# A change to a kernel

A Trainium2 kernel in Tile for eight cores. Each change is traced through the code before it is run; then its result is given, and at the end why.

## The inputs

From the reference program:

~~~python
kernel_name = 'mk_adaln_d1_jaxref_r4_4d9074'
~~~

The reference program's inputs, by name, type and shape, before any split over the cores:

~~~text
L0_attn_x: bfloat16 [4, 1024, 256]
L0_attn_Wq: bfloat16 [256, 256]
L0_attn_Wv: bfloat16 [256, 256]
L0_attn_Wo: bfloat16 [256, 256]
L0_attn_Wg: bfloat16 [256, 256]
L0_attn_beta: bfloat16 [16]
L0_attn_ln_gamma: bfloat16 [256]
L0_attn_ln_beta: bfloat16 [256]
L0_ffn_Wg: bfloat16 [256, 8]
L0_ffn_bg: bfloat16 [8]
L0_ffn_W1: bfloat16 [8, 256, 1024]
L0_ffn_b1: bfloat16 [8, 1024]
L0_ffn_W2: bfloat16 [8, 1024, 256]
L0_ffn_b2: bfloat16 [8, 256]
L0_c: bfloat16 [4, 256]
L0_wmod: bfloat16 [256, 1536]
~~~

## The kernel

This version passes the check below. Parts that the changes do not touch are left out, as marked.

~~~python
import numpy as np
import concourse.bass as bass
from concourse import mybir
from concourse.kernels.custom_comms.operand import get_peer_info
from concourse.libnrt import PhysicalAddress, logical_to_physical_core_id
BF = mybir.dt.bfloat16
F32 = mybir.dt.float32
I32 = mybir.dt.int32
U32 = mybir.dt.uint32
I16 = mybir.dt.int16
ALU = mybir.AluOpType
ACT = mybir.ActivationFunctionType
AX = mybir.AxisListType
D = 256
NT = 4
E = 8
FF = 1024
N0 = 160
NR = N0 - 128
BS = 64
NOV = 3
NBX = 12
W = E * N0
BIG = 512.0
CAP = 1229.0
GROUPS = [list(range(8))]
PIECES = ((0,), (1,), (2,), (3,))
def _rank_pa(arm, r):
    phys = logical_to_physical_core_id(arm.logical - arm.logical % 8 + r, arm.node_id_4)
    return PhysicalAddress.from_phys(phys, node_id=arm.node_id_4)
def input_shard_spec():
    return {
        "L0_attn_x": (("core_a", "core_b"), None, None),
        "L0_c": (("core_a", "core_b"), None),
    }
# ... lines 36 to 44 left out
    base = np.concatenate([ident, ut, ones, cd, co, ranku], 1).astype(ml_dtypes.bfloat16)
# ... lines 46 to 59 left out
def kernel(tc, ins, outs):
    nc = tc.nc
    V, S, G, T = nc.vector, nc.scalar, nc.gpsimd, nc.tensor
# ... lines 63 to 69 left out
    with ExitStack() as st:
        cp = st.enter_context(tc.tile_pool(name="const", bufs=1))
        wp = st.enter_context(tc.tile_pool(name="work", bufs=3))
        sta = ExitStack()
        ap = sta.enter_context(tc.tile_pool(name="att", bufs=1))
        ps = sta.enter_context(tc.tile_pool(name="ps", bufs=6, space=bass.MemoryType.PSUM))
        psm = sta.enter_context(tc.tile_pool(name="psm", bufs=1, space=bass.MemoryType.PSUM))
        cnt_i = [0]
        cur = [cp]
        def sb(shape, dt=F32, name=None, pool=None):
            pool = pool or cur[0]
            cnt_i[0] += 1
            return pool.tile(shape, dt, name=(name or "t") + str(cnt_i[0]))
        def pst(shape, dt=F32):
            cnt_i[0] += 1
            return ps.tile(shape, dt, tag="g", name="g" + str(cnt_i[0]))
        warm = sb([128, 1], F32, "warm")
        V.memset(warm[:], 0.0)
        S.activation(out=warm[:], in_=warm[:], func=ACT.Gelu_apprx_tanh)
        x_prev = sb([128, NT, D], BF, "xp")
        nc.scalar.dma_start(out=x_prev[:], in_=x_in[0, 0:512, :].rearrange("(i p) d -> p i d", p=128))
        bet16 = sb([16, 1], BF, "b16")
        nc.scalar.dma_start(out=bet16[:], in_=ins["L0_attn_beta"].rearrange("(p o) -> p o", o=1))
        ccol = sb([128, 2], BF, "cc")
        nc.scalar.dma_start(out=ccol[:], in_=ins["L0_c"][0, :].rearrange("(k p) -> p k", p=128))
        x_own = sb([128, NT, D], BF, "xo")
        nc.sync.dma_start(out=x_own[:], in_=x_in[0, bass.ds(half * 512, 512), :].rearrange("(i p) d -> p i d", p=128))
        base = sb([128, 768], BF, "base")
        nc.sync.dma_start(out=base[:], in_=base_d[:, :])
        ident, ut, ones = base[:, 0:128], base[:, 128:256], base[:, 256:384]
        cd, co = base[:, 384:512], base[:, 512:640]
        ranku = base[:, 640:768]
        cur[0] = ap
        wmod = sb([128, 2, 1536], BF, "wmod")
        wmv = ins["L0_wmod"].rearrange("(k p) d -> p k d", p=128)
        nc.sync.dma_start(out=wmod[:, :, 0:768], in_=wmv[:, :, 0:768])
        wnat = {}
        for nm in ("Wv", "Wg", "Wq"):
            wnat[nm] = sb([128, 2, D], BF, nm)
            nc.sync.dma_start(out=wnat[nm][:], in_=ins["L0_attn_" + nm].rearrange("(k p) d -> p k d", p=128))
        nc.sync.dma_start(out=wmod[:, :, 768:1536], in_=wmv[:, :, 768:1536])
        wnat["Wo"] = sb([128, 2, D], BF, "Wo")
        nc.sync.dma_start(out=wnat["Wo"][:], in_=ins["L0_attn_Wo"].rearrange("(k p) d -> p k d", p=128))
        cur[0] = cp
        betc = sb([128, 2], BF, "bc")
        bsrc = ins["L0_attn_beta"]
        for j in range(2):
            nc.gpsimd.dma_start(
                out=betc[:, j : j + 1],
                in_=bsrc[j * 8 : (j + 1) * 8].rearrange("(h o) -> h o", o=1).unsqueeze(1).to_broadcast([8, 16, 1]),
            )
        onesf = sb([128, 512], F32, "onesf")
        G.memset(onesf[:], 1.0)
        gbcol = sb([128, 2, 2], BF, "gb")
        nc.gpsimd.dma_start(out=gbcol[:, 0, :], in_=ins["L0_attn_ln_gamma"].rearrange("(k p) -> p k", p=128))
        nc.gpsimd.dma_start(out=gbcol[:, 1, :], in_=ins["L0_attn_ln_beta"].rearrange("(k p) -> p k", p=128))
        core = sb([128, 192], F32, "core")
        nc.sync.dma_start(out=core[:], in_=core_d[bass.ds(pid, 1), :, :].rearrange("o p f -> (o p) f"))
        small = core[:, 160:192]
        wr = sb([128, 2, E], BF, "wr")
        nc.gpsimd.dma_start(out=wr[:], in_=ins["L0_ffn_Wg"].rearrange("(k p) e -> p k e", p=128))
        bg = sb([128, E], BF, "bgr")
        G.memset(bg[:], 0.0)
        nc.gpsimd.dma_start(out=bg[0:1, :], in_=ins["L0_ffn_bg"].rearrange("(o e) -> o e", o=1))
        b1n = sb([64, 128], BF, "b1n")
        nc.gpsimd.dma_start(out=b1n[:], in_=ins["L0_ffn_b1"].rearrange("e (f p) -> (e f) p", p=128))
        b2 = sb([8, D], BF, "b2")
        nc.gpsimd.dma_start(out=b2[:], in_=ins["L0_ffn_b2"][:, :])
        w1 = sb([128, E, 2, FF], BF, "w1")
        w2 = sb([128, E, 8, D], BF, "w2")
        for e in range(E):
            nc.sync.dma_start(out=w1[:, e], in_=ins["L0_ffn_W1"][e].rearrange("(k p) f -> p k f", p=128))
            nc.sync.dma_start(out=w2[:, e], in_=ins["L0_ffn_W2"][e].rearrange("(k p) f -> p k f", p=128))
        iota = sb([128, N0 + BS], I16, "iota")
        G.iota(iota[:], [[1, N0 + BS]], base=int(BIG), channel_multiplier=0)
        onecol = sb([128, 1], BF, "onec")
        G.memset(onecol[:], 1.0 / 256)
        mhalf = sb([128, NT], F32, "mh")
        G.memset(mhalf[:], -0.5)
        def rstd_of(var_ap, n, eng=G, floor=False):
            ve = sb([128, n], F32, "ve")
            if floor:
                eng.tensor_scalar(out=ve[:], in0=var_ap, scalar1=0.0, scalar2=1e-5, op0=ALU.max, op1=ALU.add)
            else:
                eng.tensor_scalar(out=ve[:], in0=var_ap, scalar1=1e-5, scalar2=None, op0=ALU.add)
            r = sb([128, n], F32, "rs")
            G.tensor_tensor(out=r[:], in0=ve[:], in1=mhalf[:, 0:n], op=ALU.pow)
            return r
        def stats(xs):
            stt = sb([128, NT, 6], F32, "st")
            mv = sb([128, NT, 2], F32, "mv")
            for i in range(NT):
                V.bn_stats(out=stt[:, i, :], in_=xs[:, i, :])
                V.bn_aggr(out=mv[:, i, :], in_=stt[:, i, :])
            return mv
        def normalize(xs, mean, r):
            nmr = sb([128, NT], F32, "nmr")
            V.scalar_tensor_tensor(out=nmr[:], in0=mean, scalar=-1.0, in1=r[:], op0=ALU.mult, op1=ALU.mult)
            xn_ = sb([128, NT, D], BF, "xn")
            for i in (0, 2, 1, 3):
                if i < 2:
                    V.tensor_scalar(out=xn_[:, i, :], in0=xs[:, i, :], scalar1=r[:, i : i + 1], scalar2=nmr[:, i : i + 1], op0=ALU.mult, op1=ALU.add)
                else:
                    S.activation(out=xn_[:, i, :], in_=xs[:, i, :], func=ACT.Identity, scale=r[:, i : i + 1], bias=nmr[:, i : i + 1])
            return xn_
        def transpose_rows(xn_, scale, bias):
            hT_ = sb([128, 2, 512], BF, "hT")
            for k in range(2):
                tp_ = pst([128, 512], BF)
                for i in range(NT):
                    T.transpose(tp_[:, i * 128 : (i + 1) * 128], xn_[:, i, k * 128 : (k + 1) * 128], ident)
                if k == 0:
                    S.activation(out=hT_[:, k, :], in_=tp_[:], func=ACT.Identity, scale=scale[:, k : k + 1], bias=bias[:, k : k + 1])
                else:
                    V.tensor_scalar(out=hT_[:, k, :], in0=tp_[:], scalar1=scale[:, k : k + 1], scalar2=bias[:, k : k + 1], op0=ALU.mult, op1=ALU.add)
            return hT_
        def tanh(out, in_, scale):
            S.activation(out=out, in_=in_, func=ACT.Tanh, scale=scale)
        cur[0] = ap
        lam16 = sb([16, 1], F32, "l16")
        tanh(lam16[:], bet16[:], 0.5)
        V.tensor_scalar(out=lam16[:], in0=lam16[:], scalar1=0.5, scalar2=0.5, op0=ALU.mult, op1=ALU.add)
        pwr = sb([16, 512], BF, "pwr")
        V.memset(pwr[:, 511:512], 1.0)
        V.tensor_tensor_scan(out=pwr[:, 0:511][:, ::-1], data0=lam16[:].to_broadcast([16, 511]), data1=onesf[0:16, 1:512], initial=1.0, op0=ALU.mult, op1=ALU.mult)
        tcol = sb([128, 2], F32, "tc")
        tanh(tcol[:], ccol[:], 0.5)
        s2 = sb([128, 2], F32, "s2")
        V.scalar_tensor_tensor(out=s2[:], in0=tcol[:], scalar=1.0, in1=ccol[:], op0=ALU.add, op1=ALU.mult)
        sc = sb([128, 2], BF, "sc")
        S.activation(out=sc[:], in_=s2[:], func=ACT.Copy, scale=0.5)
        mv = stats(x_own)
        r1 = rstd_of(mv[:, :, 1], NT)
        wt_ps = pst([128, NT, 16], BF)
        for i in range(NT):
            T.transpose(wt_ps[:, i, :], pwr[:, i * 128 : (i + 1) * 128], ident[0:16, 0:16])
        mvp = stats(x_prev)
        rp = rstd_of(mvp[:, :, 1], NT)
        nmp = sb([128, NT], F32, "nmp")
        V.tensor_scalar(out=nmp[:], in0=mvp[:, :, 0], scalar1=-1.0, scalar2=None, op0=ALU.mult)
        wt = sb([128, 3, NT, 16], BF, "wt")
        S.copy(out=wt[:, 0], in_=wt_ps[:])
        xn = normalize(x_own, mv[:, :, 0], r1)
        mcol = sb([128, 12], F32, "mcol", cp)
        mc_ps = psm.tile([128, 12], F32, name="mc_ps", tag="sm")
        def modcols(blks):
            for blk in blks:
                for k in range(2):
                    T.matmul(mc_ps[:, blk : blk + 1], lhsT=wmod[:, k, blk * 128 : (blk + 1) * 128], rhs=sc[:, k : k + 1], start=(k == 0), stop=(k == 1))
            b0, b1_ = blks[0], blks[-1] + 1
            V.tensor_copy(out=mcol[:, b0:b1_], in_=mc_ps[:, b0:b1_])
        modcols(range(0, 6))
        V.tensor_scalar(out=mcol[:, 2:4], in0=mcol[:, 2:4], scalar1=1.0, scalar2=None, op0=ALU.add)
        sa, ca1 = mcol[:, 0:2], mcol[:, 2:4]
        sbt, cb1 = mcol[:, 6:8], mcol[:, 8:10]
        wT = {}
        def wtrans(nm):
            wT[nm] = sb([128, 2, D], BF, nm + "T")
            tp = pst([128, 2, D], BF)
            for k in range(2):
                for m in range(2):
                    T.transpose(tp[:, k, m * 128 : (m + 1) * 128], wnat[nm][:, m, k * 128 : (k + 1) * 128], ident)
            S.copy(out=wT[nm][:], in_=tp[:])
        wtrans("Wv")
        lamc = sb([128, 2], F32, "lamc", cp)
        tanh(lamc[:], betc[:], 0.5)
        V.tensor_scalar(out=lamc[:], in0=lamc[:], scalar1=0.5, scalar2=0.5, op0=ALU.mult, op1=ALU.add)
        V.tensor_tensor(out=wt[:, 1], in0=wt_ps[:], in1=rp[:].unsqueeze(2).to_broadcast([128, NT, 16]), op=ALU.mult)
        V.tensor_tensor(out=wt[:, 2], in0=wt[:, 1], in1=nmp[:].unsqueeze(2).to_broadcast([128, NT, 16]), op=ALU.mult)
        hT = transpose_rows(xn, ca1, sa)
        def proj(nm, j):
            o = pst([128, 512])
            for k in range(2):
                T.matmul(o[:], lhsT=wT[nm][:, k, j * 128 : (j + 1) * 128], rhs=hT[:, k, :], start=(k == 0), stop=(k == 1))
            return o
        hp_ps = psm.tile([128, 48], F32, name="hp_ps", tag="sm2")
        for k in range(2):
            for i in range(NT):
                T.matmul(hp_ps[:, k * 16 : (k + 1) * 16], lhsT=x_prev[:, i, k * 128 : (k + 1) * 128], rhs=wt[:, 1, i, :], start=(i == 0), stop=False)
            for i in range(NT):
                T.matmul(hp_ps[:, k * 16 : (k + 1) * 16], lhsT=ones, rhs=wt[:, 2, i, :], start=False, stop=(i == NT - 1))
        for i in range(NT):
            T.matmul(hp_ps[:, 32:48], lhsT=ones, rhs=wt[:, 0, i, :], start=(i == 0), stop=(i == NT - 1))
        hp = sb([128, 2, 16], BF, "hp")
        saw = sb([128, 2, 16], F32, "saw")
        for k in range(2):
            S.activation(out=saw[:, k, :], in_=hp_ps[:, 32:48], func=ACT.Copy, scale=sa[:, k : k + 1])
            V.scalar_tensor_tensor(out=hp[:, k, :], in0=hp_ps[:, k * 16 : (k + 1) * 16], scalar=ca1[:, k : k + 1], in1=saw[:, k, :], op0=ALU.mult, op1=ALU.add)
        v_ps = [proj("Wv", 0), proj("Wv", 1)]
        cv_ps = psm.tile([128, 2, 16], F32, name="cv_ps", tag="sm2")
        for j in range(2):
            for k in range(2):
                T.matmul(cv_ps[:, j, :], lhsT=wT["Wv"][:, k, j * 128 : (j + 1) * 128], rhs=hp[:, k, :], start=(k == 0), stop=(k == 1))
        carry = sb([128, 2], F32, "carry")
        cvm = sb([128, 2, 16], F32, "cvm")
        for j in range(2):
            V.scalar_tensor_tensor(out=cvm[:, j, :], in0=cv_ps[:, j, :], scalar=1.0, in1=core[:, j * 16 : (j + 1) * 16], op0=ALU.mult, op1=ALU.mult, accum_out=carry[:, j : j + 1])
        wtrans("Wq")
        wtrans("Wg")
        state = sb([128, 2, 512], BF, "state")
        y = sb([128, 2, 512], BF, "y")
        gate = sb([128, 2, 512], BF, "gate")
        qs = sb([128, 2, 512], BF, "qs")
        th = sb([128, 2, 512], BF, "th")
        for j in range(2):
            V.tensor_tensor_scan(out=state[:, j, :], data0=lamc[:, j : j + 1].to_broadcast([128, 512]), data1=v_ps[j][:], initial=carry[:, j : j + 1], op0=ALU.mult, op1=ALU.add)
            q_ps = proj("Wq", j)
            S.copy(out=qs[:, j, :], in_=q_ps[:])
            V.tensor_tensor(out=y[:, j, :], in0=state[:, j, :], in1=qs[:, j, :], op=ALU.mult)
        g_ps = [proj("Wg", 0), proj("Wg", 1)]
        for j in range(2):
            tanh(th[:, j, :], g_ps[j][:], 0.5)
        yc_ps = []
        z = sb([128, 2, 512], BF, "z")
        yc2 = sb([128, 2, 512], BF, "yc2")
        for j in range(2):
            yc = pst([128, 512])
            for k in range(2):
                T.matmul(yc[:], lhsT=(cd if k == j else co), rhs=y[:, k, :], start=(k == 0), stop=(k == 1))
            S.activation(out=yc2[:, j, :], in_=yc[:], func=ACT.Square)
            yc_ps.append(yc)
        for j in range(2):
            V.scalar_tensor_tensor(out=gate[:, j, :], in0=th[:, j, :], scalar=1.0, in1=g_ps[j][:], op0=ALU.add, op1=ALU.mult)
        for j in range(2):
            V.tensor_tensor(out=z[:, j, :], in0=gate[:, j, :], in1=yc_ps[j][:], op=ALU.mult)
        modcols(range(6, 10))
        V.tensor_scalar(out=mcol[:, 8:10], in0=mcol[:, 8:10], scalar1=1.0, scalar2=None, op0=ALU.add)
        gac = sb([128, 3, 2], F32, "gac")
        G.tensor_scalar(out=gac[:, 0, :], in0=mcol[:, 4:6], scalar1=0.0, scalar2=2.0, op0=ALU.is_ge, op1=ALU.mult)
        G.tensor_scalar(out=gac[:, 0, :], in0=gac[:, 0, :], scalar1=-1.0, scalar2=None, op0=ALU.add)
        G.tensor_tensor(out=gac[:, 1, :], in0=gac[:, 0, :], in1=mcol[:, 4:6], op=ALU.mult)
        G.tensor_scalar(out=gac[:, 1, :], in0=gac[:, 1, :], scalar1=0.25, scalar2=0.5, op0=ALU.max, op1=ALU.mult)
        G.tensor_tensor(out=gac[:, 2, :], in0=gac[:, 0, :], in1=gac[:, 1, :], op=ALU.mult)
        wos = sb([128, 2, D], BF, "wos")
        for m in range(2):
            G.tensor_scalar(out=wos[:, m, :], in0=wnat["Wo"][:, m, :], scalar1=gac[:, 2, m : m + 1], scalar2=None, op0=ALU.mult)
        wogb = sb([128, 2, 2, D], BF, "wogb")
        gbf = sb([128, 2, 2], F32, "gbf")
        G.tensor_copy(out=gbf[:], in_=gbcol[:])
        tp = pst([128, 2, D], BF)
        for k in range(2):
# ... lines 311 to 315 left out
        var_ps = psm.tile([128, NT], F32, name="var_ps", tag="sm")
        for i in range(NT):
            for k in range(2):
                T.matmul(var_ps[:, i : i + 1], lhsT=yc2[:, k, i * 128 : (i + 1) * 128], rhs=onecol[:], start=(k == 0), stop=(k == 1))
        r2 = rstd_of(var_ps[:], NT, V)
        x1 = sb([128, NT, D], F32, "x1", cp)
        xs = sb([128, 2, NT], F32, "xs")
        junk = sb([128, D], F32, "junk")
        for i in range(NT):
            cps = pst([128, D])
            T.matmul(cps[:], lhsT=ident, rhs=x_own[:, i, :], start=True, stop=False)
            for k in range(2):
                T.matmul(cps[:], lhsT=gate[:, k, i * 128 : (i + 1) * 128], rhs=wogb[:, 1, k, :], start=False, stop=(k == 1))
            csb = wp.tile([128, D], F32, name="csb", bufs=4)
            S.copy(out=csb[:], in_=cps[:])
            aps = pst([128, D])
            for k in range(2):
# ... lines 333 to 336 left out
        mean2 = sb([128, NT], F32, "mean2")
        V.tensor_scalar(out=mean2[:], in0=xs[:, 0, :], scalar1=1.0 / 256, scalar2=None, op0=ALU.mult)
        msq = sb([128, NT], F32, "msq")
        V.scalar_tensor_tensor(out=msq[:], in0=xs[:, 0, :], scalar=1.0 / 65536, in1=xs[:, 0, :], op0=ALU.mult, op1=ALU.mult)
        var2 = sb([128, NT], F32, "var2")
        V.scalar_tensor_tensor(out=var2[:], in0=xs[:, 1, :], scalar=1.0 / 256, in1=msq[:], op0=ALU.mult, op1=ALU.subtract)
        r3 = rstd_of(var2[:], NT, G, True)
        xn2 = normalize(x1, mean2[:], r3)
        h2T = transpose_rows(xn2, cb1, sbt)
        lg_ps = psm.tile([128, NT, E], F32, name="lg_ps", tag="sm")
        for i in range(NT):
            for k in range(2):
                T.matmul(lg_ps[:, i, :], lhsT=h2T[:, k, i * 128 : (i + 1) * 128], rhs=wr[:, k, :], start=(k == 0), stop=False)
            T.matmul(lg_ps[:, i, :], lhsT=ones, rhs=bg[:], start=False, stop=True)
        mx = sb([128, NT, 8], F32, "mx")
        mi = sb([128, NT, 8], U32, "mi")
        for i in range(NT):
            V.max_with_indices(out_max=mx[:, i, :], out_indices=mi[:, i, :], in_=lg_ps[:, i, :])
        oh = sb([128, NT, 2, E], BF, "oh")
        io8 = small[:, 0:8].unsqueeze(1).unsqueeze(1).to_broadcast([128, NT, 2, E])
        V.tensor_tensor(out=oh[:], in0=mi[:, :, 0:2].unsqueeze(3).to_broadcast([128, NT, 2, E]), in1=io8, op=ALU.is_equal)
        sel = sb([128, NT, E], BF, "sel")
        V.tensor_tensor(out=sel[:], in0=oh[:, :, 0, :], in1=oh[:, :, 1, :], op=ALU.add)
        re_ps = psm.tile([128, NT + 1, E], F32, name="re_ps", tag="sm2")
# ... lines 361 to 366 left out
        V.tensor_copy(out=rank[:], in_=re_ps[:])
        n8 = rank[:, NT, :]
        tot_ps = psm.tile([128, 16], F32, name="tot_ps", tag="sm")
        for i in range(NT):
            T.matmul(tot_ps[:], lhsT=ones, rhs=oh[:, i].rearrange("p k e -> p (k e)"), start=(i == 0), stop=(i == NT - 1))
        tot = sb([128, 16], F32, "tot")
        S.copy(out=tot[:], in_=tot_ps[:])
        scb = sb([128, 2, 128], BF, "scb")
        G.tensor_copy(out=scb[:], in_=sc[:].unsqueeze(2).to_broadcast([128, 2, 128]))
        mr_ps = pst([128, D])
        for k in range(2):
            T.matmul(mr_ps[:], lhsT=scb[:, k, :], rhs=wmod[:, k, 1280:1536], start=(k == 0), stop=(k == 1))
        gbx = sb([128, 3, D], F32, "gbx")
        S.copy(out=gbx[:, 0, :], in_=mr_ps[:])
        G.tensor_scalar(out=gbx[:, 1, :], in0=gbx[:, 0, :], scalar1=0.0, scalar2=2.0, op0=ALU.is_ge, op1=ALU.mult)
        G.tensor_scalar(out=gbx[:, 1, :], in0=gbx[:, 1, :], scalar1=-1.0, scalar2=None, op0=ALU.add)
        G.tensor_tensor(out=gbx[:, 2, :], in0=gbx[:, 1, :], in1=gbx[:, 0, :], op=ALU.mult)
        G.tensor_scalar(out=gbx[:, 2, :], in0=gbx[:, 2, :], scalar1=0.25, scalar2=None, op0=ALU.max)
        G.tensor_tensor(out=gbx[:, 0, :], in0=gbx[:, 2, :], in1=gbx[:, 1, :], op=ALU.mult)
        gbrow = gbx[:, 0, :]
        b1c = sb([128, E, 8], F32, "b1c")
        b1p = pst([128, 64], BF)
        T.transpose(b1p[:], b1n[:], ident[0:64, 0:64])
        S.copy(out=b1c[:].rearrange("p e f -> p (e f)"), in_=b1p[:])
        sta.close()
        pacc = st.enter_context(tc.tile_pool(name="pacc", bufs=1, space=bass.MemoryType.PSUM))
        pg = st.enter_context(tc.tile_pool(name="pg", bufs=1, space=bass.MemoryType.PSUM))
        ph = st.enter_context(tc.tile_pool(name="ph", bufs=2, space=bass.MemoryType.PSUM))
        py = st.enter_context(tc.tile_pool(name="py", bufs=2, space=bass.MemoryType.PSUM))
        pq = st.enter_context(tc.tile_pool(name="pq", bufs=1, space=bass.MemoryType.PSUM))
        xgp = st.enter_context(tc.tile_pool(name="xgp", bufs=5))
        htp = st.enter_context(tc.tile_pool(name="htp", bufs=5))
        allc = sb([8, 16], F32, "allc")
        with tc.collective(replica_groups=GROUPS, shared_outs=[allc[:]], sems=1) as cc:
            (recv,) = cc.sems
            inc_ = cc.remote_dma_broadcast_einops(allc[:], tot[0:1, :], remote_sem=recv, repeat="R p f -> S (R p) f")
            cc.wait_inc(recv, inc_, acquire=[allc[:]])
        Ps = {}
        Pr = sb([128, NT, E * NR], BF, "Pr")
        Po = sb([128, NT, (NOV + 1) * BS], BF, "Po")
        hts = {}
        hto = sb([128, 8, (NOV + 1) * BS], BF, "hto")
        def build(e):
            Ps[e] = xgp.tile([128, NT, N0], BF, name="P")
            for i in range(NT):
                eng = G if i == 3 and e > 0 else V
                eng.tensor_scalar(out=Ps[e][:, i, :], in0=iota[:, 0:N0], scalar1=rank[:, i, e : e + 1], scalar2=None, op0=ALU.is_equal)
        def gather(key, pv, n):
            gp = pg.tile([128, 2, N0], F32, name="gp")
            xg = xgp.tile([128, 2, N0], BF, name="xg")
            for k in range(2):
                for i in range(NT):
                    T.matmul(gp[:, k, 0:n], lhsT=xn2[:, i, k * 128 : (k + 1) * 128], rhs=pv(i), start=(i == 0), stop=(i == NT - 1))
                    yield
                V.tensor_scalar(out=xg[:, k, 0:n], in0=gp[:, k, 0:n], scalar1=cb1[:, k : k + 1], scalar2=sbt[:, k : k + 1], op0=ALU.mult, op1=ALU.add)
            xgs[key] = xg
        def up(xg, n, w, bias, out):
            for f in range(8):
                if f % 3 == 0:
                    h_ps = ph.tile([128, 3, N0], F32, name="h_ps")
                for k in range(2):
                    T.matmul(h_ps[:, f % 3, 0:n], lhsT=w(k, f), rhs=xg[:, k, 0:n], start=(k == 0), stop=(k == 1))
                S.activation(out=out(f), in_=h_ps[:, f % 3, 0:n], func=ACT.Gelu_apprx_tanh, bias=bias(f))
                yield
        def run(*gens):
            gens = list(gens)
            while gens:
                for g in list(gens):
                    if next(g, 0) == 0:
                        gens.remove(g)
        xgs = {}
        build(0)
        run(gather(0, lambda i: Ps[0][:, i, :], N0))
        build(1)
        nreg = [None]
        ex, inc = sb([128, E], F32, "ex"), sb([128, E], F32, "inc")
        eji = sb([128, NBX + 1], I32, "eji")
        oe = sb([128, NBX, E], F32, "oe")
        w1o = sb([128, NOV, 2, FF], BF, "w1o")
# ... lines 446 to 449 left out
        def oregs():
            cmpn = sb([128, E, 8], F32, "cmpn")
            V.tensor_tensor(out=cmpn[:], in0=n8.unsqueeze(2).to_broadcast([128, E, 8]), in1=small[:, 8:16].unsqueeze(1).to_broadcast([128, E, 8]), op=ALU.is_gt)
            nb = sb([128, E], F32, "nb")
            V.tensor_reduce(out=nb[:], in_=cmpn[:], op=ALU.add, axis=AX.X)
            V.tensor_tensor_scan(out=inc[:], data0=onesf[:, 0:8], data1=nb[:], initial=0.0, op0=ALU.mult, op1=ALU.add)
            V.tensor_tensor(out=ex[:], in0=inc[:], in1=nb[:], op=ALU.subtract)
            jio = small[:, 16 : 16 + NBX].unsqueeze(2).to_broadcast([128, NBX, E])
            le = sb([128, NBX, E], F32, "le")
            V.tensor_tensor(out=le[:], in0=inc[:].unsqueeze(1).to_broadcast([128, NBX, E]), in1=jio, op=ALU.is_le)
            ej = sb([128, NBX], F32, "ej")
            V.tensor_reduce(out=ej[:], in_=le[:], op=ALU.add, axis=AX.X)
            V.tensor_scalar(out=eji[:, 0:NBX], in0=ej[:], scalar1=7.0, scalar2=None, op0=ALU.min)
            V.tensor_copy(out=eji[:, NBX : NBX + 1], in_=inc[:, 7:8])
            V.tensor_tensor(out=oe[:], in0=ex[:].unsqueeze(1).to_broadcast([128, NBX, E]), in1=jio, op=ALU.is_le)
            V.tensor_tensor(out=oe[:], in0=oe[:], in1=le[:], op=ALU.subtract)
            for j in range(NOV):
                er = nc.sync.value_load(eji[0:1, j : j + 1], min_val=0, max_val=7)
                nc.sync.dma_start(out=w1o[:, j], in_=ins["L0_ffn_W1"][bass.ds(er, 1), :, :].rearrange("o (k p) f -> p (o k) f", p=128))
                nc.sync.dma_start(out=w2o[:, j], in_=ins["L0_ffn_W2"][bass.ds(er, 1), :, :].rearrange("o (k p) f -> p (o k) f", p=128))
            ex64 = sb([128, E], F32, "ex64")
# ... lines 471 to 473 left out
        def bsl(j):
            j = min(j, NOV)
            return slice(j * BS, (j + 1) * BS)
        def oprep(j, onehot, rows_):
            t1 = wp.tile([128, NT, E], F32, name="t1")
            V.tensor_tensor(out=t1[:], in0=rows_, in1=onehot.unsqueeze(1).to_broadcast([128, NT, E]), op=ALU.mult)
            V.tensor_reduce(out=oc[:, :, j], in_=t1[:], op=ALU.add, axis=AX.X)
            if j < NOV:
                V.tensor_scalar(out=oc[:, :, j], in0=oc[:, :, j], scalar1=-64.0 * j, scalar2=None, op0=ALU.add)
            t2 = wp.tile([128, 8, E], F32, name="t2")
            V.tensor_tensor(out=t2[:], in0=b1c[:].rearrange("p e f -> p f e"), in1=onehot.unsqueeze(1).to_broadcast([128, 8, E]), op=ALU.mult)
            V.tensor_reduce(out=b1o[:, j, :], in_=t2[:], op=ALU.add, axis=AX.X)
            for i in range(NT):
                V.tensor_scalar(out=Po[:, i, bsl(j)], in0=iota[:, N0 : N0 + BS], scalar1=oc[:, i, j : j + 1], scalar2=None, op0=ALU.is_equal)
        acc_ps = pacc.tile([128, NT, D], F32, name="acc_ps", tag="acc")
        Gt = sb([128, NT, E], BF, "Gt")
        b2g = sb([8, D], BF, "b2g")
        G.tensor_tensor(out=b2g[:], in0=b2[:], in1=gbrow[0:8, :], op=ALU.mult)
        def capacity():
# ... lines 493 to 499 left out
            cu_ps = pq.tile([128, NT + 2, 16], F32, name="cu_ps", tag="ct")
            def ohr(i):
                return oh[:, i, :, :].rearrange("p k e -> p (k e)")
# ... lines 503 to 505 left out
            T.matmul(cu_ps[:, NT, :], lhsT=core[0:8, 32:160], rhs=allc[:], start=True, stop=True)
            T.matmul(cu_ps[:, NT + 1, 0:8], lhsT=onesf[0:8, 0:128], rhs=allc[:, 0:8], start=True, stop=True)
            off = sb([128, 16], F32, "off")
            V.tensor_copy(out=off[:], in_=cu_ps[:, NT, :])
            V.tensor_tensor(out=off[:, 8:16], in0=off[:, 8:16], in1=cu_ps[:, NT + 1, 0:8], op=ALU.add)
            cu = sb([128, NT, 16], F32, "cu")
            V.tensor_tensor(out=cu[:], in0=cu_ps[:, 0:NT, :], in1=off[:].unsqueeze(1).to_broadcast([128, NT, 16]), op=ALU.add)
            pm = sb([128, NT * 2, E], F32, "pm")
            V.tensor_tensor(out=pm[:].rearrange("p (i k) e -> p i (k e)", k=2), in0=cu[:], in1=oh[:].rearrange("p i k e -> p i (k e)"), op=ALU.mult)
# ... lines 515 to 518 left out
            ohg = sb([128, NT, 2, E], F32, "ohg")
            V.tensor_tensor(out=ohg[:].rearrange("p i k e -> p (i k) e"), in0=oh[:].rearrange("p i k e -> p (i k) e"), in1=gkk[:].unsqueeze(2).to_broadcast([128, NT * 2, E]), op=ALU.mult)
            V.tensor_tensor(out=Gt[:], in0=ohg[:, :, 0, :], in1=ohg[:, :, 1, :], op=ALU.add)
            gT_ps = pq.tile([8, 512], BF, name="gT_ps", tag="ct")
            for i in range(NT):
                T.transpose(gT_ps[:, i * 128 : (i + 1) * 128], Gt[:, i, :], ident)
            gT = sb([8, 512], BF, "gT")
            V.tensor_copy(out=gT[:], in_=gT_ps[:])
            for i in range(NT):
                T.matmul(acc_ps[:, i, :], lhsT=gT[:, i * 128 : (i + 1) * 128], rhs=b2g[:], start=(i % 2 == 0), stop=False, skip_group_check=True)
        def ctile(pv, n, out):
            ct_ps = pq.tile([128, 512], BF, name="ct_ps", tag="ct")
            for i in range(NT):
                T.transpose(ct_ps[0:n, i * 128 : (i + 1) * 128], pv(i), ident)
                if i % 2:
                    yield
            ct = wp.tile([128, 512], BF, name="ct")
            V.tensor_copy(out=ct[0:n, :], in_=ct_ps[0:n, :])
            out.append(ct)
        def combine(ct, n, y):
            for i in range(NT):
                T.matmul(acc_ps[:, i, :], lhsT=ct[0:n, i * 128 : (i + 1) * 128], rhs=y[0:n, :], start=False, stop=False, skip_group_check=True)
                yield
        def main_down(e):
            o = []
            yield from ctile(lambda i: Ps[e][:, i, 0:128], 128, o)
            yp = py.tile([128, 264], F32, name="yp")
            for i in range(NT):
                T.matmul(yp[:, 256:257], lhsT=Ps[e][:, i, 0:128], rhs=Gt[:, i, e : e + 1], start=(i == 0), stop=(i == NT - 1))
            gs = wp.tile([128, 1], F32, name="gs")
            V.tensor_copy(out=gs[:], in_=yp[:, 256:257])
            yield
            for f in range(8):
                T.matmul(yp[:, 0:256], lhsT=hts[e][:, f, 0:128], rhs=w2[:, e, f, :], start=(f == 0), stop=(f == 7))
                yield
            y = wp.tile([128, D], BF, name="ye")
            V.scalar_tensor_tensor(out=y[:], in0=yp[:, 0:256], scalar=gs[:], in1=gbrow, op0=ALU.mult, op1=ALU.mult)
            yield
            yield from combine(o[0], 128, y)
        def cols_down(pv, parts, n, gate):
            o = []
            yield from ctile(pv, n, o)
            yt_ps = py.tile([128, 264], F32, name="yp")
            gs = gate(yt_ps)
            yield
            c = 0
            for h_, w_, w in parts:
                for m in range(2):
                    for f in range(8):
                        T.matmul(yt_ps[:, m * 128 + c : m * 128 + c + w_], lhsT=w(f, m), rhs=h_(f), start=(f == 0), stop=(f == 7))
                        if f % 4 == 3:
                            yield
                c += w_
            yt = wp.tile([128, 2, 128], BF, name="yt")
            V.tensor_copy(out=yt[:, :, 0:c], in_=yt_ps[:, 0:256].rearrange("p (m c) -> p m c", m=2)[:, :, 0:c])
            yield
            yield
            yr_ps = pq.tile([128, D], BF, name="yr_ps", tag="ct")
            for m in range(2):
                T.transpose(yr_ps[0:c, m * 128 : (m + 1) * 128], yt[:, m, 0:c], ident)
            y = wp.tile([128, D], BF, name="ye")
            V.scalar_tensor_tensor(out=y[0:c, :], in0=yr_ps[0:c, :], scalar=gs[0:c, :], in1=gbrow[0:c, :], op0=ALU.mult, op1=ALU.mult)
            yield
            yield
            yield from combine(o[0], n, y)
        def obl_down(grp, w2f):
            n = BS * len(grp)
            c0 = min(grp[0], NOV) * BS
            parts = [(lambda f, j=j: hto[:, f, bsl(j)], BS, lambda f, m, j=j: w2f(j, f, m)) for j in grp]
            def gate(ps_):
                gv = ps_[0:n, 256:264]
                for i in range(NT):
                    T.matmul(gv, lhsT=Po[:, i, c0 : c0 + n], rhs=Gt[:, i, :], start=(i == 0), stop=(i == NT - 1))
                gs = wp.tile([128, 1], F32, name="gs")
                gm = wp.tile([128, E], F32, name="gm")
                for q, j in enumerate(grp):
                    r = slice(q * BS, (q + 1) * BS)
                    V.scalar_tensor_tensor(out=gm[r, :], in0=ps_[r, 256:264], scalar=1.0, in1=oe[r, j, :], op0=ALU.mult, op1=ALU.mult, accum_out=gs[r, :])
                return gs
            return cols_down(lambda i: Po[:, i, c0 : c0 + n], parts, n, gate)
        def rem_down(g):
            es = range(4 * g, 4 * g + 4)
            parts = [(lambda f, x=x: hts[x][:, f, 128:N0], NR, lambda f, m, x=x: w2[:, x, f, m * 128 : (m + 1) * 128]) for x in es]
            def gate(ps_):
                for i in range(NT):
                    T.matmul(ps_[:, 256:260], lhsT=Pr[:, i, g * 128 : (g + 1) * 128], rhs=Gt[:, i, 4 * g : 4 * g + 4], start=(i == 0), stop=(i == NT - 1))
                gs = wp.tile([128, 1], F32, name="gs")
                gm = wp.tile([128, E], F32, name="gm")
                V.scalar_tensor_tensor(out=gm[:, 0:4], in0=ps_[:, 256:260], scalar=1.0, in1=small[:, 28:32], op0=ALU.mult, op1=ALU.mult, accum_out=gs[:])
                return gs
            return cols_down(lambda i: Pr[:, i, g * 128 : (g + 1) * 128], parts, 128, gate)
        def w1s(j, k, f):
            return w1o[:, j, k, f * 128 : (f + 1) * 128]
        def w2s(j, f, m):
            return w2o[:, j, f, m * 128 : (m + 1) * 128]
        def main_up(e):
            hts[e] = htp.tile([128, 8, N0], BF, name="ht")
            return up(xgs.pop(e), N0, lambda k, f: w1[:, e, k, f * 128 : (f + 1) * 128], lambda f: b1c[:, e, f : f + 1], lambda f: hts[e][:, f, :])
        def o_up(j, w1f):
            return up(xgs.pop(8 + j), BS, lambda k, f: w1f(j, k, f), lambda f: b1o[:, j, f : f + 1], lambda f: hto[:, f, bsl(j)])
        def o_gather(j):
            return gather(8 + j, lambda i: Po[:, i, bsl(j)], BS)
        units = [0, 1, 2, 3, 4, 8, 5, 9, 6, 10, 7]
        side = []
        def pull(n):
            while n > 0 and side:
                if next(side[0], 0) == 0:
                    side.pop(0)
                else:
                    n -= 1
        for u_i, u in enumerate(units):
            if u < 6:
                build(u + 2)
            if u == 2:
                for j in range(NOV):
                    oprep(j, oe[:, j, :], rx[:])
            nxt = units[u_i + 1] if u_i + 1 < len(units) else None
            g = iter(())
            if nxt is not None:
                g = o_gather(nxt - 8) if nxt >= 8 else gather(nxt, lambda i: Ps[nxt][:, i, :], N0)
            uu = main_up(u) if u < 8 else o_up(u - 8, w1s)
            for f in range(8):
# ... lines 641 to 664 left out
        with tc.If(nreg[0] > NOV):
# ... lines 666 to 669 left out
            with tc.For_i(0, nreg[0] - NOV):
                lej = wp.tile([128, E], F32, name="lej")
                V.tensor_scalar(out=lej[:], in0=incj[:], scalar1=0.0, scalar2=None, op0=ALU.is_le)
                ejf = wp.tile([128, 1], F32, name="ejf")
                V.tensor_reduce(out=ejf[:], in_=lej[:], op=ALU.add, axis=AX.X)
                ejx = wp.tile([128, 1], I32, name="ejx")
# ... lines 676 to 716 left out
~~~

## The check

Each version is built for the chip and then run in the instruction-level simulator with its race detector on. The run must end, and the outputs must be finite and agree with the reference within bounds. A version can fail by a data race, a semaphore race, a deadlock, NaN or inf, wrong values, a read of memory that it has not written, or a refusal by the build. The simulator fills memory that was never written with NaN and refuses most reads of bytes that still belong to an earlier tile. Tile gives a tile its slot at its first write; tiles of one tag take their slots in the order in which the code first writes them, while other ready work may be reordered; a deadlock over slots is found when the kernel is built. The race detector takes semaphore waits and drains, with what follows from them, as order. Queue order serves between TensorE's matmuls and transposes, except in the row-tile case below; on another engine it does not order a compute instruction's write after an earlier compute instruction's read, whatever the distance. It also counts as data races, when nothing orders them, two engines on one PSUM bank and 32-partition quadrant, reads included; two matmuls from different row tiles of one tiling mode into one bank and quadrant; and two Pool instructions in which different Q7 cores both read or both write the same 16 partitions, the cores being counted from each operand's start partition. A wait on an engine's compute instruction covers its earlier compute instructions. Most reads of SBUF or PSUM bytes last written under another tensor's name are refused, padding included.

## Change 1, to the kernel above

~~~diff
--- before.py
+++ after.py
@@ -111,30 +111,30 @@
         wnat["Wo"] = sb([128, 2, D], BF, "Wo")
         nc.sync.dma_start(out=wnat["Wo"][:], in_=ins["L0_attn_Wo"].rearrange("(k p) d -> p k d", p=128))
         cur[0] = cp
-        betc = sb([128, 2], BF, "bc")
-        bsrc = ins["L0_attn_beta"]
-        for j in range(2):
-            nc.gpsimd.dma_start(
-                out=betc[:, j : j + 1],
-                in_=bsrc[j * 8 : (j + 1) * 8].rearrange("(h o) -> h o", o=1).unsqueeze(1).to_broadcast([8, 16, 1]),
-            )
         onesf = sb([128, 512], F32, "onesf")
         G.memset(onesf[:], 1.0)
+        mhalf = sb([128, NT], F32, "mh")
+        G.memset(mhalf[:], -0.5)
+        hs = sb([16, 16, 16], F32, "hs")
+        hsi = sb([16, 16, 16], I32, "hsi")
+        G.iota(hsi[:], [[1, 16], [0, 16]], base=0, channel_multiplier=-1)
+        G.tensor_scalar(out=hs[:], in0=hsi[:], scalar1=0.0, scalar2=None, op0=ALU.is_equal)
+        sel16 = hs[:].rearrange("h a b -> h (a b)")
         gbcol = sb([128, 2, 2], BF, "gb")
-        nc.gpsimd.dma_start(out=gbcol[:, 0, :], in_=ins["L0_attn_ln_gamma"].rearrange("(k p) -> p k", p=128))
-        nc.gpsimd.dma_start(out=gbcol[:, 1, :], in_=ins["L0_attn_ln_beta"].rearrange("(k p) -> p k", p=128))
+        nc.sync.dma_start(out=gbcol[:, 0, :], in_=ins["L0_attn_ln_gamma"].rearrange("(k p) -> p k", p=128))
+        nc.sync.dma_start(out=gbcol[:, 1, :], in_=ins["L0_attn_ln_beta"].rearrange("(k p) -> p k", p=128))
         core = sb([128, 192], F32, "core")
         nc.sync.dma_start(out=core[:], in_=core_d[bass.ds(pid, 1), :, :].rearrange("o p f -> (o p) f"))
         small = core[:, 160:192]
         wr = sb([128, 2, E], BF, "wr")
-        nc.gpsimd.dma_start(out=wr[:], in_=ins["L0_ffn_Wg"].rearrange("(k p) e -> p k e", p=128))
+        nc.sync.dma_start(out=wr[:], in_=ins["L0_ffn_Wg"].rearrange("(k p) e -> p k e", p=128))
         bg = sb([128, E], BF, "bgr")
         G.memset(bg[:], 0.0)
-        nc.gpsimd.dma_start(out=bg[0:1, :], in_=ins["L0_ffn_bg"].rearrange("(o e) -> o e", o=1))
+        nc.sync.dma_start(out=bg[0:1, :], in_=ins["L0_ffn_bg"].rearrange("(o e) -> o e", o=1))
         b1n = sb([64, 128], BF, "b1n")
-        nc.gpsimd.dma_start(out=b1n[:], in_=ins["L0_ffn_b1"].rearrange("e (f p) -> (e f) p", p=128))
+        nc.sync.dma_start(out=b1n[:], in_=ins["L0_ffn_b1"].rearrange("e (f p) -> (e f) p", p=128))
         b2 = sb([8, D], BF, "b2")
-        nc.gpsimd.dma_start(out=b2[:], in_=ins["L0_ffn_b2"][:, :])
+        nc.sync.dma_start(out=b2[:], in_=ins["L0_ffn_b2"][:, :])
         w1 = sb([128, E, 2, FF], BF, "w1")
         w2 = sb([128, E, 8, D], BF, "w2")
         for e in range(E):
@@ -144,8 +144,6 @@
         G.iota(iota[:], [[1, N0 + BS]], base=int(BIG), channel_multiplier=0)
         onecol = sb([128, 1], BF, "onec")
         G.memset(onecol[:], 1.0 / 256)
-        mhalf = sb([128, NT], F32, "mh")
-        G.memset(mhalf[:], -0.5)
         def rstd_of(var_ap, n, eng=G, floor=False):
             ve = sb([128, n], F32, "ve")
             if floor:
@@ -188,23 +186,23 @@
         cur[0] = ap
         lam16 = sb([16, 1], F32, "l16")
         tanh(lam16[:], bet16[:], 0.5)
-        V.tensor_scalar(out=lam16[:], in0=lam16[:], scalar1=0.5, scalar2=0.5, op0=ALU.mult, op1=ALU.add)
-        pwr = sb([16, 512], BF, "pwr")
-        V.memset(pwr[:, 511:512], 1.0)
-        V.tensor_tensor_scan(out=pwr[:, 0:511][:, ::-1], data0=lam16[:].to_broadcast([16, 511]), data1=onesf[0:16, 1:512], initial=1.0, op0=ALU.mult, op1=ALU.mult)
         tcol = sb([128, 2], F32, "tc")
         tanh(tcol[:], ccol[:], 0.5)
+        mv = stats(x_own)
+        r1 = rstd_of(mv[:, :, 1], NT, V)
+        V.tensor_scalar(out=lam16[:], in0=lam16[:], scalar1=0.5, scalar2=0.5, op0=ALU.mult, op1=ALU.add)
         s2 = sb([128, 2], F32, "s2")
         V.scalar_tensor_tensor(out=s2[:], in0=tcol[:], scalar=1.0, in1=ccol[:], op0=ALU.add, op1=ALU.mult)
         sc = sb([128, 2], BF, "sc")
         S.activation(out=sc[:], in_=s2[:], func=ACT.Copy, scale=0.5)
-        mv = stats(x_own)
-        r1 = rstd_of(mv[:, :, 1], NT)
+        pwr = sb([16, 512], BF, "pwr")
+        V.memset(pwr[:, 511:512], 1.0)
+        V.tensor_tensor_scan(out=pwr[:, 0:511][:, ::-1], data0=lam16[:].to_broadcast([16, 511]), data1=onesf[0:16, 1:512], initial=1.0, op0=ALU.mult, op1=ALU.mult)
         wt_ps = pst([128, NT, 16], BF)
         for i in range(NT):
             T.transpose(wt_ps[:, i, :], pwr[:, i * 128 : (i + 1) * 128], ident[0:16, 0:16])
         mvp = stats(x_prev)
-        rp = rstd_of(mvp[:, :, 1], NT)
+        rp = rstd_of(mvp[:, :, 1], NT, V)
         nmp = sb([128, NT], F32, "nmp")
         V.tensor_scalar(out=nmp[:], in0=mvp[:, :, 0], scalar1=-1.0, scalar2=None, op0=ALU.mult)
         wt = sb([128, 3, NT, 16], BF, "wt")
@@ -230,10 +228,13 @@
                 for m in range(2):
                     T.transpose(tp[:, k, m * 128 : (m + 1) * 128], wnat[nm][:, m, k * 128 : (k + 1) * 128], ident)
             S.copy(out=wT[nm][:], in_=tp[:])
-        wtrans("Wv")
+        for nm in ("Wv", "Wg", "Wq"):
+            wtrans(nm)
         lamc = sb([128, 2], F32, "lamc", cp)
-        tanh(lamc[:], betc[:], 0.5)
-        V.tensor_scalar(out=lamc[:], in0=lamc[:], scalar1=0.5, scalar2=0.5, op0=ALU.mult, op1=ALU.add)
+        lm_ps = psm.tile([128, 2], F32, name="lm_ps", tag="sm2")
+        for j in range(2):
+            T.matmul(lm_ps[:, j : j + 1], lhsT=sel16[:, j * 128 : (j + 1) * 128], rhs=lam16[:], start=True, stop=True)
+        S.copy(out=lamc[:], in_=lm_ps[:])
         V.tensor_tensor(out=wt[:, 1], in0=wt_ps[:], in1=rp[:].unsqueeze(2).to_broadcast([128, NT, 16]), op=ALU.mult)
         V.tensor_tensor(out=wt[:, 2], in0=wt[:, 1], in1=nmp[:].unsqueeze(2).to_broadcast([128, NT, 16]), op=ALU.mult)
         hT = transpose_rows(xn, ca1, sa)
@@ -264,21 +265,23 @@
         cvm = sb([128, 2, 16], F32, "cvm")
         for j in range(2):
             V.scalar_tensor_tensor(out=cvm[:, j, :], in0=cv_ps[:, j, :], scalar=1.0, in1=core[:, j * 16 : (j + 1) * 16], op0=ALU.mult, op1=ALU.mult, accum_out=carry[:, j : j + 1])
-        wtrans("Wq")
-        wtrans("Wg")
         state = sb([128, 2, 512], BF, "state")
         y = sb([128, 2, 512], BF, "y")
         gate = sb([128, 2, 512], BF, "gate")
         qs = sb([128, 2, 512], BF, "qs")
         th = sb([128, 2, 512], BF, "th")
+        gsb = sb([128, 2, 512], BF, "gsb")
+        for j in range(2):
+            g_ps = proj("Wg", j)
+            tanh(th[:, j, :], g_ps[:], 0.5)
+            S.copy(out=gsb[:, j, :], in_=g_ps[:])
+            G.tensor_tensor(out=th[:, j, :], in0=th[:, j, :], in1=gsb[:, j, :], op=ALU.mult)
+            G.tensor_tensor(out=gate[:, j, :], in0=th[:, j, :], in1=gsb[:, j, :], op=ALU.add)
         for j in range(2):
             V.tensor_tensor_scan(out=state[:, j, :], data0=lamc[:, j : j + 1].to_broadcast([128, 512]), data1=v_ps[j][:], initial=carry[:, j : j + 1], op0=ALU.mult, op1=ALU.add)
             q_ps = proj("Wq", j)
             S.copy(out=qs[:, j, :], in_=q_ps[:])
             V.tensor_tensor(out=y[:, j, :], in0=state[:, j, :], in1=qs[:, j, :], op=ALU.mult)
-        g_ps = [proj("Wg", 0), proj("Wg", 1)]
-        for j in range(2):
-            tanh(th[:, j, :], g_ps[j][:], 0.5)
         yc_ps = []
         z = sb([128, 2, 512], BF, "z")
         yc2 = sb([128, 2, 512], BF, "yc2")
@@ -288,8 +291,6 @@
                 T.matmul(yc[:], lhsT=(cd if k == j else co), rhs=y[:, k, :], start=(k == 0), stop=(k == 1))
             S.activation(out=yc2[:, j, :], in_=yc[:], func=ACT.Square)
             yc_ps.append(yc)
-        for j in range(2):
-            V.scalar_tensor_tensor(out=gate[:, j, :], in0=th[:, j, :], scalar=1.0, in1=g_ps[j][:], op0=ALU.add, op1=ALU.mult)
         for j in range(2):
             V.tensor_tensor(out=z[:, j, :], in0=gate[:, j, :], in1=yc_ps[j][:], op=ALU.mult)
         modcols(range(6, 10))
@@ -351,7 +352,9 @@
         mx = sb([128, NT, 8], F32, "mx")
         mi = sb([128, NT, 8], U32, "mi")
         for i in range(NT):
-            V.max_with_indices(out_max=mx[:, i, :], out_indices=mi[:, i, :], in_=lg_ps[:, i, :])
+            V.max(out=mx[:, i, :], in_=lg_ps[:, i, :])
+        for i in range(NT):
+            V.max_index(out=mi[:, i, :], in_max=mx[:, i, :], in_values=lg_ps[:, i, :])
         oh = sb([128, NT, 2, E], BF, "oh")
         io8 = small[:, 0:8].unsqueeze(1).unsqueeze(1).to_broadcast([128, NT, 2, E])
         V.tensor_tensor(out=oh[:], in0=mi[:, :, 0:2].unsqueeze(3).to_broadcast([128, NT, 2, E]), in1=io8, op=ALU.is_equal)
@@ -416,7 +419,7 @@
             xg = xgp.tile([128, 2, N0], BF, name="xg")
             for k in range(2):
                 for i in range(NT):
-                    T.matmul(gp[:, k, 0:n], lhsT=xn2[:, i, k * 128 : (k + 1) * 128], rhs=pv(i), start=(i == 0), stop=(i == NT - 1))
+                    T.matmul(gp[:, k, 0:n], lhsT=xn2[:, i, k * 128 : (k + 1) * 128], rhs=pv(i), start=(k + i == 0), stop=(i == NT - 1), skip_group_check=True)
                     yield
                 V.tensor_scalar(out=xg[:, k, 0:n], in0=gp[:, k, 0:n], scalar1=cb1[:, k : k + 1], scalar2=sbt[:, k : k + 1], op0=ALU.mult, op1=ALU.add)
             xgs[key] = xg
@@ -425,7 +428,7 @@
                 if f % 3 == 0:
                     h_ps = ph.tile([128, 3, N0], F32, name="h_ps")
                 for k in range(2):
-                    T.matmul(h_ps[:, f % 3, 0:n], lhsT=w(k, f), rhs=xg[:, k, 0:n], start=(k == 0), stop=(k == 1))
+                    T.matmul(h_ps[:, f % 3, 0:n], lhsT=w(k, f), rhs=xg[:, k, 0:n], start=(f % 3 + k == 0), stop=(k == 1), skip_group_check=True)
                 S.activation(out=out(f), in_=h_ps[:, f % 3, 0:n], func=ACT.Gelu_apprx_tanh, bias=bias(f))
                 yield
         def run(*gens):
@@ -544,12 +547,12 @@
             yield from ctile(lambda i: Ps[e][:, i, 0:128], 128, o)
             yp = py.tile([128, 264], F32, name="yp")
             for i in range(NT):
-                T.matmul(yp[:, 256:257], lhsT=Ps[e][:, i, 0:128], rhs=Gt[:, i, e : e + 1], start=(i == 0), stop=(i == NT - 1))
+                T.matmul(yp[:, 256:257], lhsT=Ps[e][:, i, 0:128], rhs=Gt[:, i, e : e + 1], start=(i == 0), stop=(i == NT - 1), skip_group_check=True)
             gs = wp.tile([128, 1], F32, name="gs")
             V.tensor_copy(out=gs[:], in_=yp[:, 256:257])
             yield
             for f in range(8):
-                T.matmul(yp[:, 0:256], lhsT=hts[e][:, f, 0:128], rhs=w2[:, e, f, :], start=(f == 0), stop=(f == 7))
+                T.matmul(yp[:, 0:256], lhsT=hts[e][:, f, 0:128], rhs=w2[:, e, f, :], start=False, stop=(f == 7), skip_group_check=True)
                 yield
             y = wp.tile([128, D], BF, name="ye")
             V.scalar_tensor_tensor(out=y[:], in0=yp[:, 0:256], scalar=gs[:], in1=gbrow, op0=ALU.mult, op1=ALU.mult)
@@ -565,7 +568,7 @@
             for h_, w_, w in parts:
                 for m in range(2):
                     for f in range(8):
-                        T.matmul(yt_ps[:, m * 128 + c : m * 128 + c + w_], lhsT=w(f, m), rhs=h_(f), start=(f == 0), stop=(f == 7))
+                        T.matmul(yt_ps[:, m * 128 + c : m * 128 + c + w_], lhsT=w(f, m), rhs=h_(f), start=False, stop=(f == 7), skip_group_check=True)
                         if f % 4 == 3:
                             yield
                 c += w_
@@ -588,7 +591,7 @@
             def gate(ps_):
                 gv = ps_[0:n, 256:264]
                 for i in range(NT):
-                    T.matmul(gv, lhsT=Po[:, i, c0 : c0 + n], rhs=Gt[:, i, :], start=(i == 0), stop=(i == NT - 1))
+                    T.matmul(gv, lhsT=Po[:, i, c0 : c0 + n], rhs=Gt[:, i, :], start=(i == 0), stop=(i == NT - 1), skip_group_check=True)
                 gs = wp.tile([128, 1], F32, name="gs")
                 gm = wp.tile([128, E], F32, name="gm")
                 for q, j in enumerate(grp):
@@ -601,7 +604,7 @@
             parts = [(lambda f, x=x: hts[x][:, f, 128:N0], NR, lambda f, m, x=x: w2[:, x, f, m * 128 : (m + 1) * 128]) for x in es]
             def gate(ps_):
                 for i in range(NT):
-                    T.matmul(ps_[:, 256:260], lhsT=Pr[:, i, g * 128 : (g + 1) * 128], rhs=Gt[:, i, 4 * g : 4 * g + 4], start=(i == 0), stop=(i == NT - 1))
+                    T.matmul(ps_[:, 256:260], lhsT=Pr[:, i, g * 128 : (g + 1) * 128], rhs=Gt[:, i, 4 * g : 4 * g + 4], start=(i == 0), stop=(i == NT - 1), skip_group_check=True)
                 gs = wp.tile([128, 1], F32, name="gs")
                 gm = wp.tile([128, E], F32, name="gm")
                 V.scalar_tensor_tensor(out=gm[:, 0:4], in0=ps_[:, 256:260], scalar=1.0, in1=small[:, 28:32], op0=ALU.mult, op1=ALU.mult, accum_out=gs[:])
~~~

### Trace

1. The diff, in order.
 - Constants: `betc` and its DMAs go; `mhalf` moves up; new `hs` F32 and `hsi` I32 [16,16,16], with view `sel16`.
 - Loads of `gbcol`, `wr`, `bg`, `b1n`, `b2` move from gpsimd to sync.
 - `stats(x_own)` moves ahead of `pwr`; `r1` and `rp` use V for their first op.
 - `wtrans` runs for Wv, Wg, Wq together (tag g); `lamc` comes from `lm_ps`, tag sm2.
 - Gate: new `gsb`, two Pool ops per j, `g_ps` now before the scans.
 - `max_with_indices` becomes `max` plus `max_index`.
 - `gather`, `up`: only the first matmul of the tile keeps start.
 - `main_down`, `cols_down`: the down matmuls have `start=False`; the gate matmuls before them keep `start=(i == 0)`.

2. Does `sel16` give the same lambda as `betc`? The iota pattern `[[1, 16], [0, 16]]` with multiplier -1 gives a - h at [h, a, b]. The comparison leaves 1.0 where a == h. Column j*128+p has a = 8j + p//16, so output p of column j is lam16[8j + p//16]. At j=0, p=17 that is head 1; at j=1, p=127 it is head 15. The removed broadcast put head j*8+h on partitions 16h to 16h+15, which agrees. Both operands are F32 with K=16, M=128.

3. Who writes `lam16`, `hs` and `lm_ps` before their reads? V rescales `lam16` in place before the matmul is coded; G fills `hsi`, then `hs`, on the same 16 partitions in both ops, so one core serves them. The j=1 start clears bits but not data, and the j=0 group is already complete. `S.copy(out=lamc[:], in_=lm_ps[:])` reads both columns, then frees sm2 for `hp_ps`. That chain goes only forwards.

4. Can tag g (6 slots) run into a cycle? First writes go `wt_ps`, three `wtrans` tiles, two `tp_`, two v, two g, two q, two yc. `wt_ps` is last read by `wt[:, 1]`, which needs only `rp`. The `wtrans` tiles are freed by S.copy, the g tiles by S, and the v tiles by the scans, each needing `carry` and `lamc`. With v0, v1 held, four slots remain for g and q, whose readers depend on no later g tile. yc0 and yc1 are held to `z`, whose gate is done from SBUF. No cycle appears.

5. Is the Pool gate legal and equal? `g_ps` is read only by S (tanh and copy); Pool reads `th` and `gsb`, both SBUF. th*g, then th*g + g, equals (th+1)*g apart from extra bf16 rounding, of the order that bf16 `th` already had. The in-place write is elementwise on the same partitions.

6. Do the sync DMAs cast? The Trainium skill says a cast needs the GpSimd path. Tiles are BF; `bet16`, `wmod`, `wnat`, `w1` already go into BF tiles by scalar or sync from inputs of the same set, so bf16 sources are the consistent reading. The [128,2] column form also occurs for `ccol`. `bg` is memset by G and then partly overwritten; Tile tracks that pair.

7. `V.max` reads 8 PSUM columns and writes `mx`; `max_index` takes one SBUF and one PSUM tensor. All four `mx` slices are written before the second loop. `mi` keeps its dtype and shape. `rstd_of(..., V)` still ends in the Pool pow with `mhalf`, written earlier.

8. `gather`: `gp` is 2*160*4 = 1280 bytes, one bank. At k=0, i=0 start clears the bank's bits on all four quadrants (M=128). At k=1, i=0 columns 160 on have clear bits, so it overwrites; i=1 to 3 add. `up`: `h_ps` is 1920 bytes, one bank; f=0, 3, 6 start a fresh tile, while f=1, 2, 4, 5 and 7 write columns whose bits are clear. M is 128 in all. Both hold.

9. `main_down`: the gate matmul into `yp[:, 256:257]` has lhsT `Ps[e][:, i, 0:128]`, M=128, so its start clears the bits of the whole bank on four quadrants. f=0 into columns 0:256 overwrites, f=1 to 7 add. `rem_down` likewise has M=128, and its four parts write disjoint columns.

10. `obl_down`: does its gate clear as much? `gv = ps_[0:n, 256:264]` with `n = BS * len(grp)`. For two blocks n=128, which covers everything. For one block n=64, so M=64. The skill's PSUM page gives the region a starting matmul clears as the bank times only the quadrants it writes: here partitions 0 to 63. The down matmul `yt_ps[:, m * 128 + c : ...]` has lhsT `w2s(j, f, m)` of 128 columns and writes all 128 partitions with `start=False`.

11. Must a one-block group exist? `NOV = 3`, BS=64, and a group cannot exceed 128 partitions, so it holds at most two blocks; slot 3 of `Po` serves the overflow loop. Three blocks therefore leave at least one alone, whatever the unprinted call lines choose.

12. What are the bits on partitions 64 to 127 then? `py` has two buffers, shared by every `yp` and `yt_ps` under name `yp`. An earlier `main_down` in that slot set bits on columns 0:256 of all quadrants and left its outputs there. For n=64 the first f at m=0 writes columns 0:64, at m=1 columns 128:192; on partitions 64 to 127 it adds to the old outputs. The old `start=(f == 0)` cleared all four quadrants; that is gone.

13. Does this reach an output? `yt` copies all partitions, and the transpose turns partitions 64 to 127 into features 64 to 127 and 192 to 255 of y. They are multiplied by `gs` and added into `acc_ps`. An unused block has `oe` = 0, so `gs` is 0 and the stale finite values vanish; a used third block, or one in the runtime loop, carries them. Whether some core fills it depends on the draw.

14. Forecast. Steps 2 to 9 close. The single-block clear in steps 10 to 13 is independent of schedule and gives finite stale sums, so wrong values are expected. The accumulation could instead be refused as reading an earlier tile, which is less likely, and a draw in which no single block is used would pass.

Verdict before the run: it gives wrong values (chance of passing: 17 in 100).

### Result

The version read memory that it had not written, or went out of bounds.

~~~text
concourse.bass_interp.WorkerFailure: Worker process crashed during simulation: 1 (exit code 1), 2 (exit code 1), 3 (exit code 1), 4 (exit code 1), 5 (exit code 1), 6 (exit code 1), 7 (exit code 1), 8 (exit code 1)
Worker 1 raised RuntimeError: Attempt to read data for psum tensor yp_1591 (id: 104) accessed memory that's potentially conflicting with
- yp_1470 (line 564, id: 96)
(The other workers' errors are in this exception's `raised`, and on stderr.)
~~~

## Trying a fix

Steps 10 to 12 found it. Line 564 creates `yt_ps` in `cols_down`, so `yp_1470` is an earlier such tile; `yp_1591` is likely the one-block tile, whose accumulation reads its stale partitions 64 to 127. The first 128-row down matmul must clear all four quadrants after the gate.

~~~diff
--- before.py
+++ after.py
@@ -569,5 +569,5 @@
                 for m in range(2):
                     for f in range(8):
-                        T.matmul(yt_ps[:, m * 128 + c : m * 128 + c + w_], lhsT=w(f, m), rhs=h_(f), start=False, stop=(f == 7), skip_group_check=True)
+                        T.matmul(yt_ps[:, m * 128 + c : m * 128 + c + w_], lhsT=w(f, m), rhs=h_(f), start=(c + m + f == 0), stop=(f == 7), skip_group_check=True)
                         if f % 4 == 3:
                             yield
~~~

The start now comes once per tile, on a matmul of M=128, so columns 0:256 have clear bits on every partition before their first write. Each later column group overwrites, then adds. The finished gate sums lose their bits but keep their data. No tile or space is added. What remains is a fault in the left-out lines, or the extra bf16 rounding of `gate` passing a bound that the crash hid. Chance of passing: 86 in 100.

The patched version passed the check.

The pass confirms that clearing all four quadrants before the down sums is enough; the patched version was not run on a chip. The patch cures the fault and adds no wait. "The start now comes once per tile" holds of the down matmuls alone: the gate in `cols_down` keeps its own `start=(i == 0)`, so a tile has two. The lines that call `obl_down` are left out, so the one-block group is read from `NOV = 3` and the limit of 128 partitions. The pass supports this, because where the gate covers 128 partitions the added start finds the bits of columns 0:256 already clear. The second is redundant for 128-partition groups, and it gives up a little of the change's thinning of starts.

## Why change 1 failed

The Trainium skill's PSUM page decides the case: a starting matmul clears bits over its bank times only the quadrants it writes, and a matmul without start adds wherever a bit is still set. Before the change, `start=(f == 0)` on every column group of 128 output partitions protected these lines, whatever the gate had covered. By the same page a chip would add the stale sums silently, giving wrong output where that block's `gs` is not zero (not run).

The trace in hindsight. Steps 10 to 12 reached the cause; steps 13 and 14 misjudged how it shows. Step 13 followed the stale sums through `scalar=gs[0:c, :]` to `acc_ps` and made the result depend on the draw. The refusal comes earlier, at the accumulating matmul, before any `gs` is applied and whether or not a core fills the block. Step 14 called "refused as reading an earlier tile" less likely, though the check's text states that rule and step 12 had just established that the matmul adds to an earlier tile's outputs. Its last clause, that a draw in which no single block is used would pass, fails for the same reason.

Step 12 assumed that the earlier tile was one of `main_down`; the message's line is the `yt_ps` of `cols_down`. The mechanism is the same, since such a tile also sets bits on all quadrants.

The clears claimed for `gather`, `up`, `main_down` and `rem_down` recount correctly: each starting matmul there covers 128 partitions. The patched version leaves those lines alone and passed, so no second fault showed.

To carry over. When a change leaves one starting matmul to clear a PSUM bank for later `start=False` matmuls, compare the quadrants it writes with theirs for the smallest group. Where they fall short in a reused slot whose bits an earlier tile left set, expect this simulator to refuse the accumulate as a read of the earlier tile before any wrong value appears.
